# A change to a kernel

A Trainium2 kernel in raw Bass. Each change is traced through the code before it is run; then its result is given, and at the end why.

## The inputs

From the reference program:

~~~python
kernel_name = 'mk_early_fusion_embed_d1_tok_img768_r4_afc35c'
~~~

The reference program's inputs, by name, type and shape:

~~~text
x: float32 [64, 3, 224, 224]
x_txt: int32 [64, 32]
mask_BS_i1_0: int32 [64, 32]
_lenS: int32 [64]
L0_tok_W: float32 [768, 192]
L0_tok_b: float32 [192]
L0_tok_pos_table: float32 [197, 192]
L0_tok_class_token: float32 [1, 1, 192]
L0_txt_word_emb: float32 [30522, 192]
L0_txt_pos_emb: float32 [128, 192]
L0_txt_type_emb: float32 [2, 192]
L0_txt_ln_gamma: float32 [192]
L0_txt_ln_beta: float32 [192]
L0_attn_w1: float32 [16, 3]
L0_attn_b1: float32 [16]
L0_attn_w2: float32 [16, 16]
L0_attn_b2: float32 [16]
L0_attn_w3: float32 [192, 16]
L0_attn_b3: float32 [192]
L0_attn_freq: float32 [16]
L0_attn_deltas_abs: float32 [192]
L0_attn_bias: float32 [192]
L0_ffn_router_w: float32 [192, 4]
L0_ffn_router_b: float32 [4]
L0_ffn_w1: float32 [4, 192, 192]
L0_ffn_b1: float32 [4, 192]
L0_ffn_w2: float32 [4, 192, 192]
L0_ffn_b2: float32 [4, 192]
~~~

## The kernel

This version passes the check below. Parts that the changes do not touch are left out, as marked.

~~~python
import concourse.bass as bass
from concourse import mybir
F32 = mybir.dt.float32
F16 = mybir.dt.float16
I32 = mybir.dt.int32
U32 = mybir.dt.uint32
ALU = mybir.AluOpType
ACT = mybir.ActivationFunctionType
AX = mybir.AxisListType.X
B = 64
D = 192
NPATCH = 196
KC = 6
TXT = 32
L = 1 + NPATCH + TXT
NQ = 2 * B
CLS = L - 1 - 128
RW = D + 4
MEAN, RSTD, ROWID, NMR = D, D + 1, D + 2, D + 3
PAIRS = B // 2
# ... lines 21 to 29 left out
RT = 32
RG = NQ // RT
XS, WS = 16.0, 256.0
US, GS = 1024.0, 512.0
KS = 1.0 / 16
CONV_OUT = 1.0 / (KS * US * 2 * L)
CONV_BIAS = KS * 2 * L
# ... lines 37 to 43 left out
LN_EPS, TXT_EPS = 1e-5, 1e-12
# ... lines 45 to 48 left out
def build(nc, a):
    import contextlib
    ctx = contextlib.ExitStack()
    with ctx:
        def sb(name, shape, dt):
            return ctx.enter_context(nc.sbuf_tensor(name, shape, dt))
        def sem(name):
            return ctx.enter_context(nc.semaphore(name))
# ... lines 57 to 60 left out
        h = sb("h", [128, NQ, RW], F32)
        ARENA = 104576
        arena = sb("arena", [128, ARENA // 4], F32)
        top = [0]
        def carve(shape, dt):
            n = 1
            for s in shape:
                n *= s
            size = (n * (2 if dt == F16 else 4) + 31) // 32 * 8
            v = arena[:, top[0]:top[0] + size]
            top[0] += size
            assert top[0] * 4 <= ARENA, (top[0] * 4, shape)
            if dt != F32:
                v = v.bitcast(dt)
            v = v[:, 0:n]
            if len(shape) == 2:
                v = v.rearrange("p (a b) -> p a b", b=shape[1])
            elif len(shape) == 3:
                v = v.rearrange("p (a b c) -> p a b c", b=shape[1], c=shape[2])
            elif len(shape) == 4:
                v = v.rearrange("p (a b c d) -> p a b c d", b=shape[1], c=shape[2], d=shape[3])
            return v
        xin = carve([4, KC, 384], F32)
# ... lines 84 to 87 left out
        posb = carve([6, D], F32)
        lout = carve([2, D], F32)
        tokb = lout[:, 0, :]
        uclh = carve([2, D], F16)
        idsp = carve([16], I32)
        lenp = carve([16], I32)
        tmask = carve([3, 16], F32)
# ... lines 95 to 105 stand in the diff
        fused = [0]
        def slot(width):
            fused[0] += width
            assert fused[0] <= 28 * RW
            return filter_mem[:, fused[0] - width:fused[0]]
        zt, tgrid, ang, red, sin1, sin2 = (slot(L) for _ in range(6))
        cdec = slot(2 * L)
        tap = slot(2 * L).rearrange("p (a b) -> p a b", b=L)
        taphl = slot(2 * KP).bitcast(F16).rearrange("p (a b c) -> p a b c", a=2, b=2)
        fw1, fw2, fw3, fb = slot(16), slot(16), slot(D), slot(4)
        cb = slot(6).rearrange("p (a b) -> p a b", b=3)
        top[0] = 0
# ... lines 118 to 124 stand in the diff
        zthi = carve([4, 2, 2, 128], F16)
        ztlo = carve([4, 2, 2, 128], F16)
        rwraw = carve([2, E4], F32)
        rwhi = carve([2, E4], F16)
        rwlo = carve([2, E4], F16)
        logit = carve([RT, E4], F32)
        prob = carve([RT, E4], F32)
        pick = carve([RT, E4], F32)
        onehot = carve([RT, E4], F16)
        rank = carve([RT, E4], F32)
        rmax = carve([RT], F32)
        rsum = carve([RT], F32)
        run = carve([2, E4], F32)
        destf = carve([RT], F32)
        tabf = carve([4, SLOTS], F32)
        table = carve([2, SLOTS], I32)
        rstats = carve([RT, 6], F32)
        rnmr = carve([RT], F32)
# ... lines 143 to 159 left out
        mean = sb("mean", [128, NQ], F32)
        rstd = sb("rstd", [128, NQ], F32)
        s1 = sb("s1", [128, NQ], F32)
        s2 = sb("s2", [128, NQ], F32)
        dest = sb("dest", [128, NQ], I32)
        rowid = sb("rowid", [128, NQ], I32)
# ... lines 166 to 173 left out
        psum = [ctx.enter_context(nc.psum_tensor(f"bank{i}", [128, 512], F32)) for i in range(8)]
        s32, s32v, tgt, spart = small[:, 0:32], small[:, 32:64], small[:, 64:66], small[:, 66:67]
        vmask, rbias, pickw, regbase, piota = small[:, 67:68], small[:, 68:72], small[:, 72:76], small[:, 76:80], small[:, 80:81]
# ... lines 177 to 182 stand in the diff
        act_chain = sem("act_chain")
        ask = sem("ask")
        pe_filter = sem("pe_filter")
        dve_filter = sem("dve_filter")
        v = sem("vector_chain")
# ... lines 188 to 192 left out
        text_mat, text_mm, text_norm, text_affine, gb_in = (sem("text_mat"), sem("text_mm"), sem("text_norm"),
                                                            sem("text_affine"), sem("gb_in"))
# ... lines 195 to 197 left out
        h_in = sem("h_in")
        cls_split, urow_in = sem("cls_split"), sem("urow_in")
        zeroed = sem("zeroed")
        stat2 = sem("stat2")
        a_done = sem("a_done")
        u_centre, u_norm, u_norm_act, u_hi, u_lo = sem("u_centre"), sem("u_norm"), sem("u_norm_act"), sem("u_hi"), sem("u_lo")
# ... lines 204 to 219 left out
                                                         sem("fin_done"))
        t1_done, l1_done, t2_done, l2_done = sem("t1_done"), sem("l1_done"), sem("t2_done"), sem("l2_done")
        hi1_done, act_done, hi2_done = sem("hi1_done"), sem("act_done"), sem("hi2_done")
# ... lines 223 to 228 stand in the diff
        def bank3(i, n, m):
            return psum[i][:, 0:n * m].rearrange("p (a b) -> p a b", b=m)
        @block.sync
        def _(sp):
# ... lines 233 to 247 stand in the diff
            sp.dma_start(trow[0:E4, :], a["trows"]).then_inc(text_in, 16)
            def refill(lo, hi):
                with sp.Fori(lo, hi) as i:
                    for k in range(4):
                        sp.wait_ge(x_hi, 4 * i + k + 1)
                        sp.wait_ge(x_lo, 4 * i + k + 1)
                        sp.dma_start(xin[:, k, :, :], a["xt"][ds(4 * i + k + 3, 1)].rearrange("a p k t -> (a p) k t")).then_inc(x_in[k], 16)
            refill(0, 3)
            sp.wait_ge(dve_filter, 2)
            for half in range(2):
# ... lines 258 to 262 left out
                sp.dma_start(tap0_dram[half * 96:half * 96 + 96].unsqueeze(1), tap[0:96, half, 0:1]).then_inc(taps_out, 16)
            sp.wait_ge(taps_out, 16 * 8)
            sp.dma_start(ucls[0:1, 2, :], tap0_dram.unsqueeze(0)).then_inc(tap0_in, 16)
            sp.wait_ge(cls_sum, 1)
            sp.wait_ge(rows_clear, 1)
            sp.dma_start(h[CLS:CLS + 1, B:NQ, 0:D], ucls[0:1, 0:1, :].to_broadcast([1, B, D])).then_inc(h_in, 16)
            sp.wait_ge(proj_out, 1)
            for n in range(4):
                sp.dma_start(h[64 + n:65 + n, B:NQ, 0:D],
                             lout[64 * (n % 2):64 * (n % 2) + 64, n // 2, :]).then_inc(h_in, 16)
            refill(3, 5)
            sp.wait_ge(text_mm, 16)
            sp.dma_start(amat[:, 0:2 * D], a["gb"]).then_inc(gb_in, 16)
# ... lines 276 to 278 left out
            sp.dma_start(urow[0:1, :], uclh[0:1, 0, :]).then_inc(urow_in, 16)
            sp.dma_start(urow[1:2, :], uclh[0:1, 0, :]).then_inc(urow_in, 16)
            sp.dma_start(urow[2:3, :], uclh[0:1, 1, :]).then_inc(urow_in, 16)
            refill(6, 7)
            sp.wait_ge(x_hi, 29)
            sp.wait_ge(x_lo, 29)
            sp.dma_start(xin[:, 0, :, :], a["xt"][31]).then_inc(x_in[0], 16)
            sp.wait_ge(text_affine, 1)
# ... lines 287 to 293 stand in the diff
                if g >= 4:
                    sp.wait_ge(conv, g - 3)
                src = bass.AP(taps_dram.tensor, g * CG * 2 * KP + 128, [[COPY - 64, 2], [-1, 64], [1, RUN]])
# ... lines 297 to 303 left out
            sp.dma_start(h[CLS:CLS + 1, B:NQ, 0:D], ucls[0:1, 3:4, :].to_broadcast([1, B, D])).then_inc(cls_in, 16)
# ... lines 305 to 310 left out
            sp.wait_ge(scattered, 16 * (NQ + E4))
            sp.wait_ge(table_out, 1)
            def load_rows(s, k):
                for t in range(2):
                    start = sp.value_load(table[0:1, 0, ds(2 * s + t, 1)], min_val=0, max_val=DUMMY)
                    sp.dma_start(row[:, k, t, 0:RW], sorted_dram[ds(start, 128), :]).then_inc(row_in[k], 16)
            for s in range(RING):
                load_rows(s, s)
            with sp.Fori(0, STEPS // RING - 1) as i:
# ... lines 320 to 322 left out
        @block.gpsimd
        def _(pool):
            pool.memset(h[96:128, B:NQ, 0:D], 0.0).then_inc(rows_clear, 1)
# ... lines 326 to 332 stand in the diff
                    ap=idsp[:, k:k + 1].bitcast(U32), axis=0)).then_inc(gathered, 16)
            links = [0]
            def link(ins):
                links[0] += 1
                ins.then_inc(pchain, 1)
                pool.wait_ge(pchain, links[0])
# ... lines 339 to 344 left out
            link(pool.tensor_copy(amat, lenrep))
            link(pool.tensor_copy(coef[0:4], coefi[0:4]))
            link(pool.tensor_tensor(amat.rearrange("p (a b) -> p a b", b=32), amat.rearrange("p (a b) -> p a b", b=32),
                                    s32.unsqueeze(1).to_broadcast([128, 64, 32]), ALU.subtract))
            link(pool.tensor_scalar(amat, amat, 6.0, 0.2, ALU.is_equal, ALU.mult))
            link(pool.tensor_tensor(coef[0:4].rearrange("p (a b) -> p a b", b=32), coef[0:4].rearrange("p (a b) -> p a b", b=32),
                                    s32v[0:4].unsqueeze(1).to_broadcast([4, 64, 32]), ALU.subtract))
            link(pool.tensor_scalar(coef[0:4], coef[0:4], tgt[0:4, 0:1], tgt[0:4, 1:2], ALU.max, ALU.is_equal))
            a3 = amat.rearrange("p (a b) -> p a b", b=128)
            link(pool.tensor_tensor(a3, a3, tmask[:, 2, :].unsqueeze(2).to_broadcast([128, 16, 128]), ALU.mult))
            link(pool.tensor_tensor(a3, a3, blk.unsqueeze(1).to_broadcast([128, 16, 128]), ALU.mult))
            for k in range(16):
                link(pool.tensor_scalar(diag, ident[:, :], tmask[:, 1, k:k + 1], None, ALU.mult))
                link(pool.tensor_tensor(a3[:, k, :], a3[:, k, :], diag, ALU.add))
            pool.sem_inc(text_mat, 1)
            pool.wait_ge(text_norm, 1)
            pool.wait_ge(gb_in, 16)
            gam = amat[:, 0:D].unsqueeze(1).to_broadcast([128, 16, D])
# ... lines 363 to 369 stand in the diff
            for g in range(RG):
                pool.wait_ge(routed, g + 1)
                for q in range(RT * g, RT * g + RT):
# ... lines 373 to 387 left out
            with pool.Fori(0, STEPS // RING) as i:
                for k in range(RING):
                    store_rows(RING * i + k, k)
            for k in range(RING):
# ... lines 392 to 398 stand in the diff
            def pixels(n, k, turn):
                act.wait_ge(x_in[k], 16 * turn)
                act.activation(xhi[:, k % 2], xin[:, k], ACT.Copy, scale=XS).then_inc(x_hi, 1)
                act.wait_ge(proj, n)
            def steps(lo, hi):
                with act.Fori(lo, hi) as i:
# ... lines 405 to 408 left out
            act.wait_ge(ask, 1)
            act.activation(sin1[0:16], red[0:16], ACT.Sin).then_inc(act_chain, 1)
            steps(1, 2)
            act.wait_ge(ask, 3)
            act.activation(sin2[0:16], red[0:16], ACT.Sin).then_inc(act_chain, 1)
            act.activation(cdec[0:96, 0:L], tgrid[0:96], ACT.Exp, scale=cb[0:96, 0, 1:2]).then_inc(act_chain, 1)
            act.activation(cdec[0:96, L:2 * L], tgrid[0:96], ACT.Exp, scale=cb[0:96, 1, 1:2]).then_inc(act_chain, 1)
            steps(2, 3)
            act.wait_ge(ask, 4)
            act.activation(clsm[0:1, 2:3], clsm[0:1, 1:2], ACT.Sqrt).then_inc(act_chain, 1)
            steps(3, 5)
            act.wait_ge(ask, 5)
# ... lines 421 to 459 stand in the diff
                        act.wait_ge(z_t, g * (RT // 2) + t - 3)
                    act.activation(ztok[:, t % 4, 0, :], h[:, ds(RT * g + 2 * t, 1), 0:D].rearrange("p a c -> p (a c)"),
                                   ACT.Identity, scale=rstd[:, 2 * t:2 * t + 1], bias=rnmr[:, 2 * t:2 * t + 1]).then_inc(zn_act, 1)
# ... lines 463 to 465 left out
                for t in range(RT // 2):
                    if t + 2 < RT // 2:
                        znorm(t + 2)
                    act.wait_ge(z_t, g * (RT // 2) + t + 1)
                    if t >= 4:
# ... lines 471 to 477 stand in the diff
                act.activation(xthi[0:HC, k % 2], psum[k % 2][0:HC, :].rearrange("p (a b c) -> p a b c", a=2, b=2),
                               ACT.Copy, scale=US).then_inc(hi1_done, 1)
            def gelu(n, k):
                act.wait_ge(l1_done, n + 1)
                act.activation(act1[:, k % 2], bank3(2 + k % 2, 2, D), ACT.Gelu, scale=1 / (US * WS)).then_inc(act_done, 1)
            def hi2(n, k):
                act.wait_ge(t2_done, n + 1)
                act.activation(gthi[0:HC, k % 2], psum[4 + k % 2][0:HC, :].rearrange("p (a b c) -> p a b c", a=2, b=2),
                               ACT.Copy, scale=GS).then_inc(hi2_done, 1)
            def norm(n, k, use):
# ... lines 488 to 491 left out
                act.activation(x2[:, k % 4, 0, :], row[:, k, 0, 0:D], ACT.Identity, scale=row[:, k, 0, RSTD:RSTD + 1],
                               bias=row[:, k, 0, NMR:NMR + 1]).then_inc(x2_act, 1)
            def step(n, k, it):
                inside = it is not None
# ... lines 496 to 513 left out
            with act.Fori(0, STEPS // RING - 2) as i:
                for k in range(RING):
                    step(RING * i + k + RING, k, i)
            for n in range(STEPS - RING, STEPS + 2):
# ... lines 518 to 525 stand in the diff
                    o = psum[4 + k // 2][:, (k % 2) * D:(k % 2) * D + D]
                    pe.matmul(o, amat[:, kk * 128:kk * 128 + 128], we[:, kk, :], start=True, stop=False)
                    pe.matmul(o, coef[0:E4, kk * 128:kk * 128 + 128], trow[0:E4, :], start=False, stop=True).then_inc(text_mm, 1)
            pe.wait_ge(w_split, 1)
            def project(k, o, t):
                xh, xl = xhi[:, k % 2, :, t * 128:t * 128 + 128], xlo[:, k % 2, :, t * 128:t * 128 + 128]
                for c in range(KC):
                    pe.matmul(o, xh[:, c, :], whi[:, c, :], start=(c == 0), stop=False)
                    pe.matmul(o, xh[:, c, :], wlo[:, c, :], start=False, stop=False)
                    mm = pe.matmul(o, xl[:, c, :], whi[:, c, :], start=False, stop=(c == KC - 1))
                return mm
            pe.wait_ge(x_hi, 1)
            pe.wait_ge(x_lo, 1)
# ... lines 539 to 544 stand in the diff
                        n = 4 * i + k + 1
                        pe.wait_ge(x_hi, n + 1)
                        pe.wait_ge(x_lo, n + 1)
                        bank = 2 * ((k + 1) % 2)
                        project(k + 1, psum[bank][:, 0:D], 0)
                        project(k + 1, psum[bank][:, D:2 * D], 1)
                        project(k + 1, psum[bank + 1][:, 0:D], 2).then_inc(proj, 1)
                        pe.wait_ge(proj_out, n)
            steps(0, 1)
            pe.wait_ge(act_chain, 2)
            pe.matmul(psum[4][0:16, 0:L], fw2[0:16, :], sin1[0:16, :], start=True, stop=True).then_inc(pe_filter, 1)
            steps(1, 2)
            pe.wait_ge(act_chain, 3)
            for half in range(2):
                pe.matmul(psum[5 + half][0:96, 0:L], fw3[0:16, half * 96:half * 96 + 96], sin2[0:16, :],
                          start=True, stop=True).then_inc(pe_filter, 1)
# ... lines 561 to 569 left out
            pe.wait_ge(urow_in, 48)
            pe.wait_ge(proj_out, 33)
            for third in range(3):
                pe.wait_ge(u_lo, 16 * (third + 1))
                with pe.Fori(0, 4) as i:
                    for e in range(4):
                        pe.wait_ge(toep_in[e], 48 * (i + 4 * third + 1))
                        pe.wait_ge(conv_free, 4 * i + 16 * third + e + 1)
                        for c in range(CG):
# ... lines 579 to 581 left out
                            uh = uhi[:, third % 2, ds(ch, 1), :].rearrange("p a q -> p (a q)")
                            ul = ulo[:, third % 2, ds(ch, 1), :].rearrange("p a q -> p (a q)")
                            uh0 = uhi[:, third % 2, ds(ch, 1), 0:B].rearrange("p a q -> p (a q)")
                            ul0 = ulo[:, third % 2, ds(ch, 1), 0:B].rearrange("p a q -> p (a q)")
                            uc = urow[:, ds(64 * third + ch, 1)].to_broadcast([128, B])
                            o = psum[e][:, c * 128:c * 128 + 128]
                            o0, o1 = psum[e][:, c * 128:c * 128 + B], psum[e][:, c * 128 + B:c * 128 + 128]
# ... lines 589 to 601 left out
            PT = RT // 2
            with pe.Fori(0, RG) as g:
                for t in range(PT + 2):
                    if t < PT:
# ... lines 606 to 610 left out
                        for tile in range(2):
                            for c in range(2):
                                mm = pe.transpose(psum[ZB[t % 4]][0:HC, (2 * tile + c) * 128:(2 * tile + c) * 128 + 128],
# ... lines 614 to 631 left out
                pe.matmul(psum[3][:, E4 * RT:2 * E4 * RT], onesm, picks, start=True, stop=True).then_inc(z_rank, 1)
# ... lines 633 to 646 left out
            def layer(es, hi, lo, wh, wl, bank, s_done):
                for tile, e2 in enumerate(es):
                    o = psum[bank][:, tile * D:tile * D + D]
                    for c in range(2):
# ... lines 651 to 655 left out
                        mm = pe.matmul(o, lo[0:K, tile, c], w_h, start=False, stop=(c == 1))
                mm.then_inc(s_done, 1)
            def step(n, k, it, es, n1, n2):
                inside = it is not None
# ... lines 660 to 693 left out
            with pe.Fori(0, STEPS // RING - 2) as i:
# ... lines 695 to 702 left out
        def _(dve):
            count = [0]
            def link(ins):
                count[0] += 1
                ins.then_inc(v, 1)
                dve.wait_ge(v, count[0])
            def variance(chain, st, var, mu, tmp, eps):
                st2 = [st[:, :, i] for i in range(6)]
                chain(dve.tensor_tensor(mu, st2[1], st2[4], ALU.add))
                chain(dve.tensor_scalar(mu, mu, 0.5, None, ALU.mult))
                chain(dve.tensor_tensor(var, st2[1], st2[4], ALU.subtract))
                chain(dve.scalar_tensor_tensor(out=var, in0=var, scalar=0.25, in1=var, op0=ALU.mult, op1=ALU.mult))
                chain(dve.tensor_tensor(tmp, st2[2], st2[5], ALU.add))
                chain(dve.scalar_tensor_tensor(out=var, in0=tmp, scalar=1.0 / D, in1=var, op0=ALU.mult, op1=ALU.add))
                dve.tensor_scalar(var, var, eps, None, ALU.add).then_inc(ask, 1)
            def invert(chain, var, tmp, inv, answered):
                dve.wait_ge(act_chain, answered)
                chain(dve.reciprocal(inv, tmp))
                for _ in range(2):
                    chain(dve.tensor_tensor(tmp, inv, inv, ALU.mult))
                    chain(dve.tensor_tensor(tmp, tmp, var, ALU.mult))
                    chain(dve.tensor_scalar(tmp, tmp, -0.5, 1.5, ALU.mult, ALU.add))
                    chain(dve.tensor_tensor(inv, inv, tmp, ALU.mult))
# ... lines 726 to 735 stand in the diff
                                       ALU.add, ALU.mult))
                link(dve.tensor_scalar(red[0:16], ang[0:16], 1 / (2 * PI), MAGIC, ALU.mult, ALU.add))
                link(dve.tensor_scalar(red[0:16], red[0:16], -MAGIC, None, ALU.add))
                for part in (PI2A, PI2B, PI2C):
                    link(dve.scalar_tensor_tensor(out=ang[0:16], in0=red[0:16], scalar=-part, in1=ang[0:16],
                                                  op0=ALU.mult, op1=ALU.add))
                dve.tensor_scalar(red[0:16], ang[0:16], 3.1415925, -3.1415925, ALU.min, ALU.max).then_inc(ask, 1)
            c0, cu, ck, cp = (ucls[0:1, i, :] for i in range(4))
            def taps():
                dve.wait_ge(act_chain, 5)
                dve.wait_ge(pe_filter, 4)
                for half in range(2):
                    t = tap[0:96, half, :]
                    link(dve.scalar_tensor_tensor(out=t, in0=psum[5 + half][0:96, 0:L], scalar=cb[0:96, half, 0:1],
                                                  in1=cdec[0:96, half * L:half * L + L], op0=ALU.add, op1=ALU.mult))
                    link(dve.tensor_scalar(t, t, KS, None, ALU.mult))
                    link(dve.tensor_tensor(t[:, 0:1], t[:, 0:1], cb[0:96, half, 2:3], ALU.add))
                    link(dve.tensor_copy(taphl[0:96, half, 0, 128:128 + L], t))
                    dve.tensor_tensor(taphl[0:96, half, 1, 128:128 + L], t, taphl[0:96, half, 0, 128:128 + L],
                                      ALU.subtract).then_inc(dve_filter, 1)
                dve.wait_ge(dve_filter, 2)
                dve.tensor_tensor(c0, c0, cp, ALU.add).then_inc(cls_sum, 1)
                dve.wait_ge(cls_sum, 1)
                link(dve.bn_stats(cls6[0:1, 0:6], c0))
                variance(link, cls6[0:1, 0:6].unsqueeze(1), clsm[0:1, 1:2], clsm[0:1, 0:1], clsm[0:1, 2:3], LN_EPS)
            def class_token():
                invert(link, clsm[0:1, 1:2], clsm[0:1, 2:3], clsm[0:1, 3:4], 6)
                link(dve.tensor_scalar(cu, c0, clsm[0:1, 0:1], clsm[0:1, 3:4], ALU.subtract, ALU.mult))
                link(dve.tensor_scalar(uclh[0:1, 0, :], cu, US, None, ALU.mult))
                dve.scalar_tensor_tensor(out=uclh[0:1, 1, :], in0=cu, scalar=US, in1=uclh[0:1, 0, :], op0=ALU.mult,
# ... lines 766 to 768 left out
                dve.scalar_tensor_tensor(out=cp, in0=ck, scalar=CONV_OUT * US, in1=c0, op0=ALU.mult, op1=ALU.add).then_inc(cls_out, 1)
            def text_rows(half):
                for k in range(4):
                    dve.wait_ge(text_mm, 8 * half + 2 * k + 2)
                    dve.tensor_tensor(we[:, 8 * half + 2 * k:8 * half + 2 * k + 2, :], bank3(4 + k, 2, D),
                                      posb[:, 5:6, :].to_broadcast([128, 2, D]), ALU.add).then_inc(text_out, 1)
            def text_variance():
                dve.wait_ge(text_out, 8)
                for k in range(16):
                    ins = dve.bn_stats(tstats[:, k, :], we[:, k, :])
                link(ins)
                variance(link, tstats, s1[:, 0:16], mean[:, 0:16], s2[:, 0:16], TXT_EPS)
            def text_normalise():
                invert(link, s1[:, 0:16], s2[:, 0:16], rstd[:, 0:16], 7)
# ... lines 783 to 789 stand in the diff
                dve.wait_ge(x_hi, n + 1)
                dve.scalar_tensor_tensor(out=xlo[:, slot % 2, :, 0:width], in0=xin[:, slot, :, 0:width], scalar=XS,
                                         in1=xhi[:, slot % 2, :, 0:width], op0=ALU.mult, op1=ALU.subtract).then_inc(x_lo, 1)
            def tokens(n, k):
                dve.wait_ge(proj, n + 1)
                b = 2 * (n - 1)
                o0, o1 = bank3(2 * (k % 2), 2, D), psum[2 * (k % 2) + 1][:, 0:D]
                dve.scalar_tensor_tensor(out=h[:, ds(b, 2), 0:D], in0=o0, scalar=SC, in1=posb[:, 0:2, :],
                                         op0=ALU.mult, op1=ALU.add)
                dve.scalar_tensor_tensor(out=h[0:64, ds(b + B, 1), 0:D].rearrange("p a c -> p (a c)"), in0=o1[0:64],
                                         scalar=SC, in1=posb[0:64, 2, :], op0=ALU.mult, op1=ALU.add)
                dve.scalar_tensor_tensor(out=h[0:64, ds(b + B + 1, 1), 0:D].rearrange("p a c -> p (a c)"), in0=o1[64:128],
                                         scalar=SC, in1=posb[64:128, 2, :], op0=ALU.mult, op1=ALU.add).then_inc(proj_out, 1)
                dve.wait_ge(proj_out, n + 1)
                for t in range(2):
                    ins = dve.bn_stats(stats[:, ds(b + t, 1), :].rearrange("p a c -> p (a c)"),
                                       h[:, ds(b + t, 1), 0:D].rearrange("p a c -> p (a c)"))
# ... lines 807 to 815 stand in the diff
                        n = 4 * i + k + 1
                        dve.wait_ge(proj, n)
                        second(n + 1, (k + 2) % 4, i + (2 if k >= 2 else 1), 384)
                        tokens(n, k + 1)
            steps(0, 1)
            sine_argument(1)
            link(dve.memset(taphl[0:96].rearrange("p a b c -> p (a b c)").bitcast(F32), 0.0))
            link(dve.tensor_scalar(cb[0:96, :, 1], cb[0:96, :, 1], -1.0, None, ALU.mult))
            dve.tensor_scalar(cb[0:96, :, 2], cb[0:96, :, 2], CONV_BIAS, None, ALU.mult).then_inc(ask, 1)
            dve.wait_ge(ask, 3)
# ... lines 826 to 836 left out
            text_normalise()
            steps(6, 7)
            for n in range(29, 33):
                if n < 32:
# ... lines 841 to 860 stand in the diff
                dve.tensor_tensor(utmp[:, k], h[:, q, 64 * third:64 * third + 64], mean[:, q].unsqueeze(2).to_broadcast(w),
                                  ALU.subtract).then_inc(u_centre, 1)
# ... lines 863 to 869 stand in the diff
                lo = ulo[:, third % 2, :, q].rearrange("p c q -> p q c")
                dve.tensor_tensor(lo, utmp[:, k], hi, ALU.subtract).then_inc(u_lo, 1)
            def add_channels(third, i, j):
                dve.wait_ge(conv, 16 * third + 4 * i + j + 1)
                hc = h[:, :, ds(64 * third + 16 * i + 4 * j, 4)].rearrange("p q c -> p c q")
# ... lines 875 to 895 stand in the diff
                    add_channels(2, i, j)
            dve.wait_ge(conv_free, 4 + CONV_STEPS)
            dve.wait_ge(conv, CONV_STEPS)
# ... lines 899 to 908 left out
            link(dve.tensor_copy(hrow, rowid[:, :].unsqueeze(2)))
            PER, PT = 40, RT // 2
            with dve.Fori(0, RG) as g:
                n1 = [0]
                def chain(ins):
                    n1[0] += 1
                    ins.then_inc(v1, 1)
                    dve.wait_ge(v1, g * PER + n1[0])
                q0 = RT * g
                for t in range(RT):
# ... lines 919 to 925 stand in the diff
                dve.tensor_copy(h[:, ds(q0, RT), NMR:NMR + 1], rnmr.unsqueeze(2)).then_inc(z_stat, 1)
                def znorm(t):
                    if t >= 4:
                        dve.wait_ge(z_t, g * PT + t - 3)
                    dve.tensor_scalar(ztok[:, t % 4, 1, :], h[:, ds(q0 + 2 * t + 1, 1), 0:D].rearrange("p a c -> p (a c)"),
                                      mean[:, 2 * t + 1:2 * t + 2], rstd[:, 2 * t + 1:2 * t + 2], ALU.subtract,
# ... lines 932 to 934 left out
                for t in range(PT):
# ... lines 936 to 940 left out
                    dve.scalar_tensor_tensor(out=flat(ztlo[0:HC, t % 4]), in0=psum[ZB[t % 4]][0:HC, :],
                                             scalar=US, in1=flat(zthi[0:HC, t % 4]), op0=ALU.mult, op1=ALU.subtract).then_inc(z_lo, 1)
                dve.wait_ge(z_log, g * PT + PT)
                w = [128, RT, E4]
                chain(dve.scalar_tensor_tensor(out=logit, in0=bank3(2, RT, E4), scalar=1 / (US * WS),
                                               in1=rbias.unsqueeze(1).to_broadcast(w), op0=ALU.mult, op1=ALU.add))
                chain(dve.tensor_reduce(rmax, logit, AX, ALU.max))
                dve.tensor_tensor(logit, logit, rmax.unsqueeze(2).to_broadcast(w), ALU.subtract).then_inc(ask, 1)
                dve.wait_ge(z_exp, g + 1)
                chain(dve.tensor_reduce(rsum, prob, AX, ALU.add))
                chain(dve.reciprocal(rsum, rsum))
                chain(dve.tensor_tensor(prob, prob, rsum.unsqueeze(2).to_broadcast(w), ALU.mult))
                chain(dve.tensor_reduce(rmax, prob, AX, ALU.max))
                chain(dve.tensor_tensor(pick, prob, rmax.unsqueeze(2).to_broadcast(w), ALU.is_equal))
                chain(dve.tensor_tensor(pick, pick, pickw.unsqueeze(1).to_broadcast(w), ALU.mult))
                chain(dve.tensor_reduce(rmax, pick, AX, ALU.max))
                chain(dve.tensor_tensor(pick, pick, rmax.unsqueeze(2).to_broadcast(w), ALU.is_equal))
                chain(dve.tensor_scalar(rmax, piota.to_broadcast([128, RT]), CLS + 0.5, None, ALU.is_gt))
                chain(dve.tensor_scalar(rmax, rmax, tilej[:, ds(g, 1)], None, ALU.mult))
                chain(dve.tensor_scalar(rsum, rmax, -1.0, 1.0, ALU.mult, ALU.add))
                chain(dve.tensor_tensor(pick, pick, rsum.unsqueeze(2).to_broadcast(w), ALU.mult))
                dve.tensor_copy(onehot, pick).then_inc(z_pick, 1)
                dve.wait_ge(z_rank, g + 1)
                total = psum[3][:, E4 * RT:2 * E4 * RT].rearrange("p (a b) -> p a b", b=E4)
                chain(dve.tensor_copy(prob, total))
                chain(dve.memset(logit, 1.0))
                for e in range(E4):
                    ins = dve.tensor_tensor_scan(rank[:, :, e], logit[:, :, e], prob[:, :, e], run[:, 0, e:e + 1],
                                                 ALU.mult, ALU.add)
                chain(ins)
                dve.tensor_copy(run[:, 1, :], rank[:, RT - 1, :])
                chain(dve.tensor_tensor(prob, rank, prob, ALU.subtract))
                chain(dve.tensor_tensor(prob, prob, bank3(3, RT, E4), ALU.add))
                chain(dve.tensor_tensor(prob, prob, pick, ALU.mult))
                chain(dve.tensor_reduce(destf, prob, AX, ALU.add))
                chain(dve.scalar_tensor_tensor(out=destf, in0=rmax, scalar=float(1 << 20), in1=destf, op0=ALU.mult, op1=ALU.add))
                chain(dve.tensor_copy(run[:, 0, :], run[:, 1, :]))
                dve.tensor_copy(dest[:, ds(q0, RT)], destf).then_inc(routed, 1)
                assert n1[0] == PER, n1[0]
            n2 = [0]
            def tlink(ins):
                n2[0] += 1
                ins.then_inc(v2, 1)
                dve.wait_ge(v2, n2[0])
            dve.wait_ge(routed, RG)
            tlink(dve.tensor_scalar(destf[:, 0:4], run[:, 0, :], piota, None, ALU.add))
# ... lines 987 to 989 left out
            tlink(dve.tensor_scalar(tn[:, 0:4], tn[:, 0:4], 127.0, None, ALU.add))
# ... lines 991 to 1013 left out
            for one, zero, val in ((xthi, xtlo, US), (gthi, gtlo, GS)):
                dve.memset(one[96:97].rearrange("p a b c d -> p (a b c d)"), val)
                ins = dve.memset(zero[96:97].rearrange("p a b c d -> p (a b c d)"), 0.0)
            ins.then_inc(table_out, 1)
# ... lines 1018 to 1023 left out
            def residual(n, k):
                dve.wait_ge(x2_act, n + 1)
                dve.wait_ge(x2_dve, n + 1)
                dve.tensor_tensor(row[:, k, :, 0:D], row[:, k, :, 0:D], x2[:, k % 4], ALU.add).then_inc(r_done, 1)
            def low(n, k, bank, hi, lo, scale, s_hi, s_lo):
                dve.wait_ge(s_hi, n + 1)
                dve.scalar_tensor_tensor(out=flat(lo[0:HC, k % 2]), in0=psum[bank + k % 2][0:HC, :], scalar=scale,
                                         in1=flat(hi[0:HC, k % 2]), op0=ALU.mult, op1=ALU.subtract).then_inc(s_lo, 1)
            def final(n, k):
                dve.wait_ge(l2_done, n + 1)
                dve.wait_ge(r_done, n + 1)
                dve.scalar_tensor_tensor(out=row[:, k, :, 0:D], in0=bank3(6 + k % 2, 2, D), scalar=1 / (GS * WS),
                                         in1=row[:, k, :, 0:D], op0=ALU.mult, op1=ALU.add).then_inc(fin_done, 1)
# ... lines 1037 to 1070 left out
def _layout(i):
# ... lines 1072 to 1075 left out
    xt = np.empty((PAIRS, 128, KC, 3, 128), f)
# ... lines 1077 to 1080 left out
    xl = x[:, :, :, 192:196].transpose(1, 0, 3, 2).reshape(128, KC, 256)
# ... lines 1082 to 1109 left out
    zt = np.stack([t, np.cos(f(1e-4) * w), -np.sin(f(1e-4) * w)]).astype(f)
# ... lines 1111 to 1122 left out
    return {
        "xt": xt.reshape(PAIRS, 128, KC, 384), "xl": xl, "wp": g("L0_tok_W").reshape(KC, 128, D).transpose(1, 0, 2),
        "tokb": np.tile(g("L0_tok_b"), (128, 1)), "pos": pos.reshape(128, 6 * D), "cls": g("L0_tok_class_token").reshape(1, D),
# ... lines 1126 to 1129 left out
        "zt": zt, "tgrid": np.tile(t, (96, 1)), "fw1": g("L0_attn_w1").T, "fw2": g("L0_attn_w2").T, "fw3": g("L0_attn_w3").T,
# ... lines 1131 to 1150 left out
~~~

## The check

Each version is built for the chip and then run in the instruction-level simulator with its race detector on. The run must end, and the outputs must be finite and agree with the reference within bounds. A version can fail by a data race, a semaphore race, a deadlock, NaN or inf, wrong values, a read of memory that it has not written, or a refusal by the build. The simulator fills memory that was never written with NaN and refuses most reads of bytes that still belong to an earlier tile.

## Change 1, to the kernel above

~~~diff
--- before.py
+++ after.py
@@ -95,11 +95,12 @@
         blk = carve([128], F32)
         trow = carve([D], F32)
         we = carve([16, D], F32)
-        amat = carve([2048], F32)
-        coef = carve([2048], F32)
         tstats = carve([16, 6], F32)
         diag = carve([128], F32)
+        coef = carve([2048], F32)
+        stats_at = top[0]
         stats = carve([NQ, 6], F32)
+        amat = carve([2048], F32)
         lenrep, coefi = amat.bitcast(I32), coef.bitcast(I32)
         wraw = we.rearrange("p a b -> p (a b)")[:, 0:KC * D].rearrange("p (a b) -> p a b", b=D)
         filter_mem = h[0:96, NQ - 28:NQ, :].rearrange("p a b -> p (a b)")
@@ -118,7 +119,9 @@
         uhi = carve([2, TC, NQ], F16)
         ulo = carve([2, TC, NQ], F16)
         toep = carve([4, RUN], F16)
+        assert top[0] <= stats_at
         ctap = carve([4, CG, TAPW], F16)
+        assert stats_at + NQ * 6 <= top[0]
         utmp = carve([4, 8, TC], F32)
         top[0] = 0
         ztok = carve([4, 2, D], F32)
@@ -177,6 +180,7 @@
         tilej = small[:, 81:81 + RG]
         const_in = sem("const_in")
         x_in = [sem(f"x_in{i}") for i in range(4)]
+        w_in = sem("w_in")
         w_split = sem("w_split")
         x_hi, x_lo = sem("x_hi"), sem("x_lo")
         proj, proj_out = sem("proj"), sem("proj_out")
@@ -223,6 +227,7 @@
         block = ctx.enter_context(nc.Block())
         ds = bass.ds
         CONV_STEPS = D // 4
+        CONSTS = 17
         ZB = (0, 1, 4, 5)
         def flat(t):
             return t.rearrange("p a b c -> p (a b c)")
@@ -233,15 +238,16 @@
             wiring = [(ident[:, :], a["ident"]), (blk, a["blk"]), (small[:, :], a["small"]),
                       (idsp, a["idsp"]), (lenp, a["lenp"]), (rowid[:, :], a["rowid"]),
                       (posb.rearrange("p a b -> p (a b)"), a["pos"]), (tokb, a["tokb"]),
-                      (wraw, a["wp"]),
                       (zt[0:3, :], a["zt"]), (tgrid[0:96, :], a["tgrid"]),
                       (fw1[0:3, :], a["fw1"]), (fw2[0:16, :], a["fw2"]), (fw3[0:16, :], a["fw3"]),
                       (fb[0:16, :], a["fb"]), (cb[0:96, :, :], a["cb"]),
                       (ucls[0:1, 0, :], a["cls"]), (ucls[0:1, 3, :], a["pos0"])]
+            sp.dma_start(wraw, a["wp"]).then_inc(w_in, 16)
+            sp.dma_start(xin[:, 0, :, 0:256], a["xl"]).then_inc(x_in[0], 16)
+            sp.dma_start(xin[:, 1, :, :], a["xt"][0]).then_inc(x_in[1], 16)
             for dst, src in wiring:
                 sp.dma_start(dst, src).then_inc(const_in, 16)
-            sp.dma_start(xin[:, 0, :, 0:256], a["xl"]).then_inc(x_in[0], 16)
-            for n in range(1, 4):
+            for n in range(2, 4):
                 sp.dma_start(xin[:, n, :, :], a["xt"][n - 1]).then_inc(x_in[n], 16)
             sp.dma_start(lenrep, a["lenv"][0:1, :].to_broadcast([128, 2048])).then_inc(text_in, 16)
             sp.dma_start(coefi[0:E4, :], a["lenv"]).then_inc(text_in, 16)
@@ -287,7 +293,9 @@
             hj = h[:, B:NQ, :].rearrange("p (k b) c -> p k b c", b=4)
             for b4 in range(4):
                 sp.dma_start(hj[68:100, :, b4, 0:D], we[32 * b4:32 * b4 + 32, :, :]).then_inc(h_in, 16)
-            sp.wait_ge(a_done, 1)
+            sp.wait_ge(h_in, 16 * 9)
+            sp.wait_ge(urow_in, 48)
+            sp.wait_ge(a_done, 2)
             sp.wait_ge(zeroed, 2)
             sp.wait_ge(proj, 33)
             for g in range(NG):
@@ -326,7 +334,7 @@
             pool.wait_ge(rows_clear, 1)
             pool.memset(urow[:, :].bitcast(F32), 0.0).then_inc(zeroed, 1)
             pool.wait_ge(zeroed, 1)
-            pool.wait_ge(const_in, 16 * 18)
+            pool.wait_ge(const_in, 16 * CONSTS)
             pool.wait_ge(w_split, 1)
             for k in range(16):
                 pool.indirect_dma_start(we[:, k, :], None, a["word"], bass.IndirectOffsetOnAxis(
@@ -363,7 +371,7 @@
             bet = amat[:, D:2 * D].unsqueeze(1).to_broadcast([128, 16, D])
             link(pool.tensor_tensor(we, we, gam, ALU.mult))
             pool.tensor_tensor(we, we, bet, ALU.add).then_inc(text_affine, 1)
-            pool.wait_ge(a_done, 1)
+            pool.wait_ge(a_done, 2)
             pool.wait_ge(h_in, 16 * 9)
             pool.wait_ge(proj, 33)
             pool.memset(ctap.rearrange("p a c t -> p (a c t)").bitcast(F32), 0.0).then_inc(zeroed, 1)
@@ -392,7 +400,7 @@
                 pool.wait_ge(row_out[k], 32 * STEPS // RING)
         @block.scalar
         def _(act):
-            act.wait_ge(const_in, 16 * 18)
+            act.wait_ge(w_in, 16)
             act.activation(whi, wraw, ACT.Copy, scale=WS).then_inc(act_chain, 1)
             act.wait_ge(x_in[0], 16)
             act.activation(xhi[:, 0, :, 0:256], xin[:, 0, :, 0:256], ACT.Copy, scale=XS).then_inc(x_hi, 1)
@@ -421,39 +429,51 @@
             act.activation(s2[:, 0:16], s1[:, 0:16], ACT.Sqrt).then_inc(act_chain, 1)
             steps(5, 8)
             act.wait_ge(ask, 6)
-            act.activation(s2[:, :], s1[:, :], ACT.Sqrt).then_inc(act_chain, 1)
+            act.activation(s2[:, 0:B], s1[:, 0:B], ACT.Sqrt).then_inc(act_chain, 1)
             def first_part(third, i, k):
                 dst = uhi[:, third % 2, :, ds(32 * i + 8 * k, 8)].rearrange("p c q -> p q c")
                 act.activation(dst, utmp[:, k], ACT.Copy).then_inc(u_hi, 1)
+            def normalised(third, i, k):
+                for t in range(8):
+                    q = 32 * i + 8 * k + t
+                    ins = act.activation(utmp[:, k, t, :],
+                                         h[:, ds(q, 1), 64 * third:64 * third + 64].rearrange("p a c -> p (a c)"),
+                                         ACT.Identity, scale=s2[:, ds(q, 1)], bias=s1[:, ds(q, 1)])
+                ins.then_inc(u_norm_act, 1)
             act.wait_ge(a_done, 1)
+            act.wait_ge(text_affine, 1)
+            with act.Fori(0, 2) as i:
+                for k in range(4):
+                    normalised(0, i, k)
+                    act.wait_ge(u_norm_act, 4 * i + k + 1)
+                    first_part(0, i, k)
+                act.wait_ge(u_lo, 4 * i + 4)
+            act.wait_ge(ask, 7)
+            act.activation(s2[:, B:NQ], s1[:, B:NQ], ACT.Sqrt).then_inc(act_chain, 1)
+            act.wait_ge(a_done, 2)
             for third in range(3):
                 if third == 2:
                     act.wait_ge(conv, CONV_STEPS // 3)
-                with act.Fori(0, 4) as i:
+                with act.Fori(0 if third else 2, 4) as i:
                     for k in range(4):
                         if third and k % 2:
                             act.wait_ge(u_lo, 16 * third + 4 * i + k - 3)
-                            for t in range(8):
-                                q = 32 * i + 8 * k + t
-                                ins = act.activation(utmp[:, k, t, :],
-                                                     h[:, ds(q, 1), 64 * third:64 * third + 64].rearrange("p a c -> p (a c)"),
-                                                     ACT.Identity, scale=s2[:, ds(q, 1)], bias=s1[:, ds(q, 1)])
-                            ins.then_inc(u_norm_act, 1)
+                            normalised(third, i, k)
                             for j in (k - 1, k):
                                 if j % 2:
-                                    act.wait_ge(u_norm_act, 8 * third + 2 * i + (k + 1) // 2 - 8)
+                                    act.wait_ge(u_norm_act, 8 * third + 2 * i + (k + 1) // 2)
                                 else:
-                                    act.wait_ge(u_norm, 8 * third + 2 * i + (k + 1) // 2 + 8)
+                                    act.wait_ge(u_norm, 8 * third + 2 * i + (k + 1) // 2)
                                 first_part(third, i, j)
                         elif third == 0:
-                            act.wait_ge(u_norm, 4 * i + k + 1)
+                            act.wait_ge(u_norm, 4 * i + k - 7)
                             first_part(third, i, k)
             act.wait_ge(d_in, 96)
             act.activation(rwhi[0:HC], rwraw[0:HC], ACT.Copy, scale=WS).then_inc(d_split, 1)
             act.activation(w1hi[0:HC + 1], w1raw[0:HC + 1], ACT.Copy, scale=WS).then_inc(d_split, 1)
             act.activation(w2hi[0:HC + 1], w2raw[0:HC + 1], ACT.Copy, scale=WS).then_inc(d_split, 1)
             with act.Fori(0, RG) as g:
-                act.wait_ge(ask, g * 2 + 7)
+                act.wait_ge(ask, g * 2 + 8)
                 act.activation(s2[:, 0:RT], s1[:, 0:RT], ACT.Sqrt).then_inc(act_chain, 1)
                 def znorm(t):
                     if t >= 4:
@@ -471,7 +491,7 @@
                         act.wait_ge(z_log, g * (RT // 2) + t - 3)
                     act.activation(zthi[0:HC, t % 4], psum[ZB[t % 4]][0:HC, :].rearrange("p (a b c) -> p a b c", a=2, b=2),
                                    ACT.Copy, scale=US).then_inc(z_hi, 1)
-                act.wait_ge(ask, g * 2 + 8)
+                act.wait_ge(ask, g * 2 + 9)
                 act.activation(prob, logit, ACT.Exp).then_inc(z_exp, 1)
             def hi1(n, k):
                 act.wait_ge(t1_done, n + 1)
@@ -518,8 +538,6 @@
                 step(n, n % RING, None)
         @block.tensor
         def _(pe):
-            pe.wait_ge(const_in, 16 * 18)
-            pe.matmul(psum[4][0:16, 0:L], fw1[0:3, :], zt[0:3, :], start=True, stop=True).then_inc(pe_filter, 1)
             def text(half):
                 for k in range(8):
                     kk = half * 8 + k
@@ -539,6 +557,8 @@
             for t in range(2):
                 mm = project(0, psum[0][:, t * D:t * D + D], t)
             mm.then_inc(proj, 1)
+            pe.wait_ge(const_in, 16 * CONSTS)
+            pe.matmul(psum[4][0:16, 0:L], fw1[0:3, :], zt[0:3, :], start=True, stop=True).then_inc(pe_filter, 1)
             def steps(lo, hi):
                 with pe.Fori(lo, hi) as i:
                     for k in range(4):
@@ -726,10 +746,8 @@
             def deviation(chain, st, var, mu, tmp, inv, eps, answered):
                 variance(chain, st, var, mu, tmp, eps)
                 invert(chain, var, tmp, inv, answered)
-            dve.wait_ge(const_in, 16 * 18)
             dve.wait_ge(act_chain, 1)
             dve.scalar_tensor_tensor(out=wlo, in0=wraw, scalar=WS, in1=whi, op0=ALU.mult, op1=ALU.subtract).then_inc(w_split, 1)
-            link(dve.tensor_tensor(posb[:, 0:5, :], posb[:, 0:5, :], tokb.unsqueeze(1).to_broadcast([128, 5, D]), ALU.add))
             def sine_argument(layer):
                 dve.wait_ge(pe_filter, layer + 1)
                 link(dve.tensor_scalar(ang[0:16], psum[4][0:16, 0:L], fb[0:16, layer:layer + 1], fb[0:16, 2:3],
@@ -783,7 +801,6 @@
                 for k in range(16):
                     ins = dve.tensor_scalar(we[:, k, :], we[:, k, :], mean[:, k:k + 1], rstd[:, k:k + 1], ALU.subtract, ALU.mult)
                 ins.then_inc(text_norm, 1)
-            sine_argument(0)
             SC = 1 / (XS * WS)
             def second(n, slot, turn, width):
                 dve.wait_ge(x_in[slot], 16 * turn)
@@ -807,9 +824,12 @@
                 return ins
             second(0, 0, 1, 256)
             second(1, 1, 1, 384)
+            dve.wait_ge(const_in, 16 * CONSTS)
+            link(dve.tensor_tensor(posb[:, 0:5, :], posb[:, 0:5, :], tokb.unsqueeze(1).to_broadcast([128, 5, D]), ALU.add))
             dve.wait_ge(proj, 1)
             dve.scalar_tensor_tensor(out=lout, in0=bank3(0, 2, D), scalar=SC, in1=posb[:, 3:5, :], op0=ALU.mult,
                                      op1=ALU.add).then_inc(proj_out, 1)
+            sine_argument(0)
             def steps(lo, hi):
                 with dve.Fori(lo, hi) as i:
                     for k in range(4):
@@ -841,20 +861,14 @@
                     dve.wait_ge(proj, n)
                     second(n + 1, (n + 1) % 4, (n + 1) // 4 + 1, 384)
                 tokens(n, n % 4)
+            def scales(lo, hi, answered):
+                deviation(link, stats[:, lo:hi, :], s1[:, lo:hi], mean[:, lo:hi], s2[:, lo:hi], rstd[:, lo:hi], LN_EPS, answered)
+                link(dve.tensor_scalar(s2[:, lo:hi], rstd[:, lo:hi], US, None, ALU.mult))
+                dve.scalar_tensor_tensor(out=s1[:, lo:hi], in0=mean[:, lo:hi], scalar=-1.0, in1=s2[:, lo:hi], op0=ALU.mult,
+                                         op1=ALU.mult).then_inc(a_done, 1)
             dve.wait_ge(urow_in, 48)
-            dve.wait_ge(h_in, 16 * 9)
-            with dve.Fori(0, 8) as i:
-                for k in range(8):
-                    ins = dve.bn_stats(stats[:, ds(8 * i + k + B, 1), :].rearrange("p a c -> p (a c)"),
-                                       h[:, ds(8 * i + k + B, 1), 0:D].rearrange("p a c -> p (a c)"))
-                ins.then_inc(stat2, 1)
-            dve.wait_ge(stat2, 8)
-            deviation(link, stats, s1[:, :], mean[:, :], s2[:, :], rstd[:, :], LN_EPS, 8)
-            link(dve.tensor_scalar(s2[:, :], rstd[:, :], US, None, ALU.mult))
-            dve.scalar_tensor_tensor(out=s1[:, :], in0=mean[:, :], scalar=-1.0, in1=s2[:, :], op0=ALU.mult,
-                                     op1=ALU.mult).then_inc(a_done, 1)
-            dve.wait_ge(a_done, 1)
             dve.wait_ge(proj, 33)
+            scales(0, B, 8)
             def normalise(third, i, k, nth):
                 q = ds(32 * i + 8 * k, 8)
                 w = [128, 8, TC]
@@ -863,7 +877,8 @@
                 dve.wait_ge(u_centre, nth)
                 dve.tensor_tensor(utmp[:, k], utmp[:, k], s2[:, q].unsqueeze(2).to_broadcast(w), ALU.mult).then_inc(u_norm, 1)
             def split(third, i, k, nth):
-                dve.wait_ge(u_norm, nth)
+                if nth is not None:
+                    dve.wait_ge(u_norm, nth)
                 dve.wait_ge(u_hi, 16 * third + 4 * i + k + 1)
                 q = ds(32 * i + 8 * k, 8)
                 hi = uhi[:, third % 2, :, q].rearrange("p c q -> p q c")
@@ -875,21 +890,34 @@
                 dve.scalar_tensor_tensor(out=hc, in0=bank3(j, 4, NQ), scalar=CONV_OUT, in1=hc, op0=ALU.mult,
                                          op1=ALU.add).then_inc(conv_free, 1)
             dve.sem_inc(conv_free, 4)
-            with dve.Fori(0, 4) as i:
+            dve.wait_ge(h_in, 16 * 9)
+            with dve.Fori(0, 2) as i:
                 for k in range(4):
-                    normalise(0, i, k, 4 * i + k + 1)
+                    for t in range(8):
+                        q = B + 32 * i + 8 * k + t
+                        ins = dve.bn_stats(stats[:, ds(q, 1), :].rearrange("p a c -> p (a c)"),
+                                           h[:, ds(q, 1), 0:D].rearrange("p a c -> p (a c)"))
+                    ins.then_inc(stat2, 1)
+                    split(0, i, k, None)
+            dve.wait_ge(stat2, 8)
+            scales(B, NQ, 9)
+            dve.wait_ge(a_done, 2)
+            dve.wait_ge(u_lo, 8)
+            with dve.Fori(2, 4) as i:
                 for k in range(4):
-                    split(0, i, k, 4 * i + k + 1)
+                    normalise(0, i, k, 4 * i + k - 7)
+                for k in range(4):
+                    split(0, i, k, 4 * i + k - 7)
                 dve.wait_ge(u_lo, 4 * i + 4)
             for third in range(1, 3):
                 with dve.Fori(0, 4) as i:
                     for k in (0, 2):
-                        normalise(third, i, k, 8 * third + 2 * i + k // 2 + 9)
+                        normalise(third, i, k, 8 * third + 2 * i + k // 2 + 1)
                     for k in range(4):
                         add_channels(third - 1, i, k)
                         if third == 2 and k == 0:
                             dve.wait_ge(conv, 16)
-                        split(third, i, k, 8 * third + 2 * i + k // 2 + 9)
+                        split(third, i, k, 8 * third + 2 * i + k // 2 + 1)
                     dve.wait_ge(u_lo, 16 * third + 4 * i + 3)
             with dve.Fori(0, 4) as i:
                 for j in range(4):
@@ -919,7 +947,7 @@
                     ins = dve.bn_stats(rstats[:, t, :], h[:, ds(q0 + t, 1), 0:D].rearrange("p a c -> p (a c)"))
                 chain(ins)
                 mu, inv = mean[:, 0:RT], rstd[:, 0:RT]
-                deviation(chain, rstats, s1[:, 0:RT], mu, s2[:, 0:RT], inv, LN_EPS, g + 9)
+                deviation(chain, rstats, s1[:, 0:RT], mu, s2[:, 0:RT], inv, LN_EPS, g + 10)
                 chain(dve.scalar_tensor_tensor(out=rnmr, in0=mu, scalar=-1.0, in1=inv, op0=ALU.mult, op1=ALU.mult))
                 dve.tensor_copy(h[:, ds(q0, RT), MEAN:MEAN + 1], mu.unsqueeze(2))
                 dve.tensor_copy(h[:, ds(q0, RT), RSTD:RSTD + 1], inv.unsqueeze(2))
~~~

### Trace

1. Hunks in order.
 - Arena: `tstats`, `diag`, `coef`, `stats`, `amat` reordered; `stats_at` kept.
 - Two asserts placed around `ctap`.
 - New semaphore `w_in`; `CONSTS = 17`.
 - SP: `wraw`, `xl`, `xt[0]` are issued before the constants.
 - SP Toeplitz prologue: waits on `h_in` 144, `urow_in` 48, `a_done` 2.
 - Pool: `const_in` count and `a_done` 2.
 - ACT: `w_in` wait, split Sqrt, `normalised`, an early loop over query groups 0 and 1, changed counts.
 - PE: the `fw1` matmul moves behind projection 0.
 - DVE: the `const_in` wait, `posb` add and `sine_argument(0)` move; `scales(0, B, 8)` and `scales(B, NQ, 9)` replace one `deviation`; the second half's `bn_stats` interleave with `split`; counts change; router answer is `g + 10`.

2. Constants. `wiring` holds ident, blk, small, idsp, lenp, rowid, posb, tokb (8), zt, tgrid (10), fw1, fw2, fw3 (13), fb, cb (15), two `ucls` (17). 17 * 16 = 272 is the full count. ACT reads `wraw` after `w_in` 16. DVE reads it after `act_chain` 1, which ACT raises after that wait. Pool overwrites `we` only after `w_split` 1. These close.

3. Early loads. `x_in[0]` first receives `xl`, `x_in[1]` receives `xt[0]`, and the remaining loop issues slots 2 and 3. Each slot's first full count is 16 as before. The moved `fw1` matmul waits for 272; `psum[4]` is not a projection bank. DVE does the `posb` add before writing `lout`, which aliases `tokb`, with a `link` between. Closed.

4. Could the new PE, ACT and DVE starts wait in a cycle? DVE runs `second(0)`, `second(1)`, then needs `proj` 1. PE gives it from `x_hi` 1 and `x_lo` 1, then issues the filter matmul, and DVE's `sine_argument(0)` follows `proj_out` 1. ACT's first Sin waits for `ask` 1; its preceding pixel steps need `proj` and input DMAs, which do not need that Sin. No cycle appears in the printed lines.

5. `ask` values from DVE: sine 0 is 1, sine 1 is 2, the `cb` scale is 3, class variance 4, text variance 5, first half 6, second half 7. Router g=0 gives 8 and 9, matching `g * 2 + 8` and `g * 2 + 9`. `act_chain`: weights 1, Sin 2 and 3, Exp 4 and 5, class Sqrt 6, text 7, halves 8 and 9, router g=0 10. At g=3 the router waits 14 and 15 on `ask` and 13 on `act_chain`. All agree.

6. Convolution counts. Early ACT raises `u_norm_act` to 4 in i=0 and 8 in i=1. It then waits on `u_lo` 4 and 8, freeing `utmp`. DVE's `split(0, i, k, None)` waits on `u_hi` 1..8, each after the ACT copy. The later DVE half, i=2 k=0, uses `u_norm` 1; i=3 k=3 uses 8. In third 1, i=0, DVE's k=0 gives 9 and ACT's k=1 gives `u_norm_act` 9. The last, third 2, i=3, k=3, gives 16+6+2 = 24, equal to 8+8+8. Closed.

7. Does early `utmp` or `uhi` overwrite live bytes? ACT waits for `text_affine` 1, which follows the last Pool read of `amat`; PE's reads precede `text_mm` 16. DVE's `a_done` 1 is behind `proj` 33, so the PE operands are finished. `ulo` is written by DVE only after `h_in` 144. `stats` may lie under `ctap`: its memset and the tap DMAs wait for `a_done` 2. `RUN` and `TAPW` are in omitted lines, so the asserts cannot be summed. The placement has guards wherever printed.

8. Do ACT's early reads of `h` meet SP's stores? ACT reads queries 0..63. SP writes `h[..., B:NQ, ...]`, from 64. The two halves of `s1` and `s2` are likewise disjoint while ACT reads 0..63 and DVE fills 64..127. Closed.

9. Who orders the first-half statistics before `scales(0, B, 8)`? In `tokens`, the lines are `dve.wait_ge(proj_out, n + 1)`, then two
 `ins = dve.bn_stats(stats[:, ds(b + t, 1), :]...)`, then `return ins`. No increment is attached. For n=1, b=0, stats 0 and 1 are written, with many waits on later DVE results behind them. For n=16, b=30, the same holds. For n=32, b=62, stats 62 and 63 are written last.

10. The final caller is the bare `tokens(n, n % 4)`; the returned instruction is dropped. Next in the new stream are `dve.wait_ge(urow_in, 48)` and `dve.wait_ge(proj, 33)`. The first is met by three SP copies of `uclh`, the second by PE's last projection, which precedes those `bn_stats`. Neither is raised by, or after, the writes of stats 62 and 63. The `proj_out` 33 wait stands before the `bn_stats` and covers the `h` writes, not these `bn_stats`.

11. The next engine instruction is `chain(dve.tensor_tensor(mu, st2[1], st2[4], ALU.add))` with `st = stats[:, 0:64, :]`. It reads columns 1 and 4 of entries 62 and 63. The semaphore increment in `link` follows this reader, so it orders nothing before it.

12. Does one engine's queue order supply the missing edge? The Trainium skill's VectorE page says the DRAIN does not make a same-engine read-after-write safe without a semaphore, and measures stale reads for adjacent instructions. Queue order therefore does not close it. The removed block supplied the edge: 64 later `bn_stats`, the last of each eight incrementing `stat2`, and `dve.wait_ge(stat2, 8)` before `deviation`. In the new code that wait stands only before `scales(B, NQ, 9)`, too late for the first half.

13. The second half is sound in this respect: each group's last `bn_stats` raises `stat2`, and 8 is awaited. The text path also uses `link(ins)` after its last `bn_stats`. Only the first-half boundary lacks completion ordering.

14. Weighing: the arena aliases and counters close on the printed lines, save the assert sums that rest on omitted constants. The unordered pair at n=32 is present on every schedule, since program text alone fixes it. The forecast is that the race detector reports the `bn_stats` writes of `stats` entries 62 and 63 against the first `tensor_tensor` of `scales(0, B, 8)`.

Verdict before the run: it fails with a data race (chance of passing: 5 in 100).

### Result

The version failed with a data race.

~~~text
RaceCondition: Single-core race (core 0)
READ(arena) without proper synchronization with prior op WRITE(arena) which is DVE instruction #301, but this READ is only synchronized with DVE instructions through #300.
Prior Instruction I-14030 : DVE BNStats wait:S[proj_out]>=33 out=[dt.float32@arena_set+22820:[[26144, 128], [1, 6]]] in=[dt.float32@h_set+12152:[[25088, 128], [1, 192]]] 
Current Instruction I-14034 : DVE TensorTensor wait:S[proj]>=33 out=[dt.float32@mean_set:[[128, 128], [1, 64]]] in=[dt.float32@arena_set+22449:[[26144, 128], [6, 64]], dt.float32@arena_set+22452:[[26144, 128], [6, 64]]] op=AluOpType.add  update:S[vector_chain]++1
~~~

## Trying a fix

Steps 9 to 12 found this fault. I-14030, DVE #301, is the last `bn_stats` of `tokens(32, 0)`, writing entry 63 of `stats` at 22820 + 6; I-14034 is the first `tensor_tensor` of `scales(0, B, 8)`. Its `proj` 33 wait leaves #301 uncovered.

~~~diff
--- before.py
+++ after.py
@@ -861,5 +861,6 @@
                     dve.wait_ge(proj, n)
                     second(n + 1, (n + 1) % 4, (n + 1) // 4 + 1, 384)
-                tokens(n, n % 4)
+                ins = tokens(n, n % 4)
+            link(ins)
             def scales(lo, hi, answered):
                 deviation(link, stats[:, lo:hi, :], s1[:, lo:hi], mean[:, lo:hi], s2[:, lo:hi], rstd[:, lo:hi], LN_EPS, answered)
~~~

`tokens` returns its last `bn_stats`, which carries no increment. `link(ins)` gives it one on `v` and waits for it before `scales` reads `stats[:, 0:64, :]`. `link` counts at build time and stands outside every loop, so later waits on `v` shift with it. The second half already has `stat2`. A fault hidden behind this one, likely in the arena overlaps resting on left-out sizes, is the remaining risk. Chance of passing: 87 in 100.

The patched version passed the check.

The run confirms that one completion edge behind the first half's last `bn_stats` suffices for the check; the patched version was not run on a chip. The patch cures the fault and gives up only the overlap across that wait. Raising and awaiting `stat2` there, with later counts shifted, would also do. The try misreads the write: "writing entry 63" should be entry 62, since 22820 - 22448 = 372 = 62 * 6. That start is 22820 itself, not 22820 + 6, and I-14030 is the first of the two `bn_stats` of `tokens(32, 0)`, not the last: its input starts at 12152 = 62 * 196. The last one, for entry 63, follows it and is the one that `link(ins)` marks.

## Why change 1 failed

The deciding rule, that on VectorE queue order alone does not cover a same-engine read after write, comes from the message and the Trainium skill's VectorE page. Before the change, the second half's `bn_stats` and the `stat2` wait stood ahead of the one `deviation` and protected its reads.

Harm on a chip was not run. That page says one intervening DVE op removes the measured staleness, which fits entry 62. Entry 63 is written by the instruction just before the reader, which takes it as the last element of each input; whether a chip would read it stale was not run.

The trace in hindsight. Steps 9 to 12 decided it. The message confirms the reader, the waits on `proj_out` 33 and `proj` 33, and entry 62; it does not name entry 63, which the code puts in the same gap. Recounted and holding: 17 constants, `ask` 14 and 15 and `act_chain` 13 at g=3, `u_norm_act` 24 at the end, b=62 at n=32. Step 7 left the arena asserts open because `RUN` and `TAPW` are omitted; the build and the patched version settle that they hold. The patched version also clears the new counts and start order in the simulator. The trace named no second fault, and the run showed none.

To carry over. When a statistics pass is split and its consumer moves ahead of an old completion wait, check that the last producer before the new consumer, or a later instruction of the same engine's datapath, carries a completion increment that is awaited before the consumer, or, where both run on one engine, that an explicit drain stands between them; a wait met before the producer, or queue order alone, does not cover it.
